# A change to a kernel

A Trainium2 kernel in raw Bass. Each change is traced through the code before it is run; then its result is given, and at the end why.

## The inputs

From the reference program:

~~~python
kernel_name = 'mk_recurrent_d1_jaxref_r2_9886c4'
_drawn_inputs = setup_inputs
def setup_inputs(seed: int=0):
    np.random.seed(seed)
    _w = jnp.asarray
    def _L0_attn_setup():
        import jax, jax.numpy as jnp
        import numpy as np
        D_MODEL = 512
        NUM_HEADS = 16
        HEAD_DIM = D_MODEL // NUM_HEADS
        THETA = 10000.0
        B, T = (4, 1024)
        def _cos_sin(seq_len, head_dim, theta):
            freqs = 1.0 / theta ** (jnp.arange(0, head_dim, 2, dtype=jnp.float32) / head_dim)
            t = jnp.arange(seq_len, dtype=jnp.float32)
            angles = jnp.outer(t, freqs)
            return jnp.concatenate([jnp.cos(angles), jnp.sin(angles)], axis=-1)
        def _apply_rope(x, cos_sin):
            x1 = x[..., 0::2]
            x2 = x[..., 1::2]
            half = x.shape[-1] // 2
            cos = cos_sin[:, :half]
            sin = cos_sin[:, half:]
            out = jnp.stack([x1 * cos - x2 * sin, x1 * sin + x2 * cos], axis=-1)
            return out.reshape(x.shape)
        key = jax.random.key(seed)
        k1, k2, k3 = jax.random.split(key, 3)
        x = jax.random.normal(k1, (B, T, D_MODEL), dtype=jnp.float32)
        W_qkv = jax.random.normal(k2, (3 * D_MODEL, D_MODEL), dtype=jnp.float32) * D_MODEL ** (-0.5)
        W_out = jax.random.normal(k3, (D_MODEL, D_MODEL), dtype=jnp.float32) * D_MODEL ** (-0.5)
        return {'x': x, 'W_qkv': W_qkv, 'W_out': W_out}
    _L0_attn_in = _L0_attn_setup()
    def _L0_ffn_setup():
        import jax, jax.numpy as jnp
        import numpy as np
        EMBED = 512
        NUM_EXPERTS = 8
        TOP_K = 2
        key = jax.random.key(seed)
        ks = jax.random.split(key, 6)
        scale = EMBED ** (-0.5)
        return {'x': jax.random.normal(ks[0], (4, 2048, EMBED), jnp.float32), 'router_w': jax.random.normal(ks[1], (EMBED, NUM_EXPERTS), jnp.float32) * scale, 'router_b': jnp.zeros((NUM_EXPERTS,), jnp.float32), 'we_gate': jax.random.normal(ks[2], (NUM_EXPERTS, EMBED, EMBED), jnp.float32) * scale, 'we_up': jax.random.normal(ks[3], (NUM_EXPERTS, EMBED, EMBED), jnp.float32) * scale, 'we_down': jax.random.normal(ks[4], (NUM_EXPERTS, EMBED, EMBED), jnp.float32) * scale}
    _L0_ffn_in = _L0_ffn_setup()
    _d = {'L0_attn_x': _L0_attn_in['x'], 'L0_attn_W_qkv': _L0_attn_in['W_qkv'], 'L0_attn_W_out': _L0_attn_in['W_out'], 'L0_ffn_router_w': _L0_ffn_in['router_w'], 'L0_ffn_router_b': _L0_ffn_in['router_b'], 'L0_ffn_we_gate': _L0_ffn_in['we_gate'], 'L0_ffn_we_up': _L0_ffn_in['we_up'], 'L0_ffn_we_down': _L0_ffn_in['we_down']}
    _x0 = _d['L0_attn_x']
    _d['L0_attn_x'] = jax.random.normal(jax.random.fold_in(jax.random.key(seed), 1), (4, 2048, 512), dtype=_x0.dtype)
    del _x0
    return _d
def setup_inputs(seed=0):
    import zlib
    import numpy as np
    out = dict(_drawn_inputs(seed))
    spreads = {'L0_ffn_router_b': (0.0, 0.643)}
    factors = {}
    for name, (base, spread) in spreads.items():
        noise = np.random.default_rng([zlib.crc32(name.encode()), seed]).standard_normal(out[name].shape)
        drawn = base * np.exp(spread * noise) if base else spread * noise
        out[name] = jnp.asarray(drawn.astype(out[name].dtype))
    for name, factor in factors.items():
        out[name] = (out[name] * factor).astype(out[name].dtype)
    return out
~~~

## The kernel

This version passes the check below. Parts that the changes do not touch are left out, as marked.

~~~python
import concourse.bass as bass
from concourse import mybir
from contextlib import ExitStack
B, T, D = 4, 2048, 512
H, DH = 16, 32
E = 8
P = 128
NTOK = B * T
KD = D // P
CH = 512
TPC = CH // P
NCH = NTOK // CH
CPB = T // CH
NT = NTOK // P
QUAD = P // DH
NG = H // QUAD
NIT = B * NG
BLK = 256
# ... lines 19 to 25 left out
UP = 1
PASSES = ((0, 0), (0, 1), (1, 0))
def build(nc, x, wqkvT, woutT, rwT, rb, wg, wu, wd, cos, sin, cmask, cmaskT, identb, ident, cst, out):
# ... lines 29 to 31 left out
    def dram(name, shape, dt):
        return nc.dram_tensor(name, shape, dt, kind="Internal").ap()
# ... lines 34 to 40 left out
    def scope(ctx, stage, sems=None):
        def sb(name, shape, dt):
            return ctx.enter_context(nc.sbuf_tensor(f"{stage}_{name}", shape, dt))
        def ps(name):
            return ctx.enter_context(nc.psum_tensor(f"{stage}_{name}", [P, 512], f32))
        def sem(name):
            s = ctx.enter_context(nc.semaphore(f"{stage}_{name}"))
            if sems is not None:
                sems.append(s)
            return s
        return sb, ps, sem
    with top:
        sb, _, _ = scope(top, "kept")
# ... lines 54 to 64 left out
def project(nc, scope, x, wqkvT, rwT, rb, cos, sin, ident, ident_sb, logits, qk_d, v_d, xn_d):
# ... lines 66 to 68 left out
    with ExitStack() as ctx:
        sems = []
        sb, ps, sem = scope(ctx, "project", sems)
# ... lines 72 to 76 left out
        with ExitStack() as c2:
            sb2, _, sem2 = scope(c2, "split")
# ... lines 79 to 84 left out
            def _(sp):
# ... lines 86 to 92 left out
            def _(dve):
# ... lines 94 to 118 left out
        tp = [ps(f"transposed{n}") for n in range(2)]
        qkp = [ps(f"qk_half{n}") for n in range(4)]
        vp = [ps(f"v_psum{n}") for n in range(2)]
# ... lines 122 to 141 left out
        def _(sp):
            for s in sems:
                sp.sem_inc(s, UP)
            for c in range(2):
                sp.dma_start(xin[c][:, :, :], rows(x, c)).then_inc(x_in[c], 16)
            with sp.Fori(0, B) as b:
                for c, j, _, _ in chunks(b):
                    sp.wait_ge(normed, (c + 1) * TPC + UP)
                    sp.sem_inc(moved_on, 1)
                    sp.dma_start(xin[j % 2][:, :, :], rows(x, c + 2)).then_inc(x_in[j % 2], 16)
                    for r in range(NPAIR):
                        q, m = c * NPAIR + r, r % 2
                        sp.wait_ge(r_hi, q * 2 + 2 + UP)
                        sp.sem_inc(moved_on, 1)
                        sp.wait_ge(r_lo[0], q + 1 + UP)
                        sp.sem_inc(moved_on, 1)
                        sp.wait_ge(r_lo[1], q + 1 + UP)
                        sp.sem_inc(moved_on, 1)
# ... lines 160 to 169 left out
        def _(dve):
            nc.vector.memset(eps[:, :], EPS).then_inc(eps_set, 1)
            def statistics(c, b, j):
# ... lines 173 to 177 left out
                dve.sem_inc(passed, 1)
                for t in range(TPC):
                    nc.vector.bn_aggr(mv[:, n, t, :], stats[:, n, t, :]).then_inc(agg, 1)
            def normalise(c, b, j, first=False):
# ... lines 182 to 188 left out
                for t in range(TPC):
                    nc.vector.tensor_scalar(xn[n][:, t, :], xin[n][:, t, :], mv[:, n, t, 0:1],
                                            rstd[:, n, t:t + 1], ALU.subtract, ALU.mult).then_inc(normed, 1)
# ... lines 192 to 205 left out
            with dve.Fori(0, B) as b:
                for c, j, b1, j1 in chunks(b):
# ... lines 208 to 211 left out
                    for r in range(NPAIR):
                        q, m = c * NPAIR + r, r % 2
                        dve.wait_ge(rots, (q - 1 if r else q) * 2 + UP)
                        for h, factors in ((0, (cs, sn)), (1, (sn, cs))):
                            dve.wait_ge(qk_full, q * 2 + h + 1 + UP)
                            for half in range(2):
                                nc.vector.tensor_tensor(prod[:, m, h, half, :], qkp[2 * m + h][:, :],
                                                        factors[half], ALU.mult).then_inc(prods, 1)
# ... lines 220 to 229 left out
        def _(pool):
            with pool.Fori(0, B) as b:
                for c, j, _, _ in chunks(b):
                    for r in range(NPAIR):
# ... lines 234 to 241 left out
                        nc.gpsimd.tensor_tensor(rot[:, 1, :], prod[:, m, 0, 1, :], prod[:, m, 1, 1, :],
                                                ALU.add).then_inc(rots, 1)
# ... lines 244 to 247 left out
        def _(act):
# ... lines 249 to 294 left out
        def _(pe):
            def turn(c, j, k):
# ... lines 297 to 302 left out
                for t in range(TPC):
                    last = nc.tensor.transpose(tp[k % 2][:, t * P:(t + 1) * P],
                                               xn[j % 2][:, t, k * P:(k + 1) * P], ident_sb[:, :])
                last.then_inc(tr, 1)
            for k in range(KD):
                turn(0, 0, k)
            with pe.Fori(0, B) as b:
                for c, j, b1, j1 in chunks(b):
# ... lines 311 to 313 left out
                    for t in range(TPC):
                        pe.wait_ge(v_cp, c * TPC + max(0, t - 1) + UP)
                        for m, (k, (a, w2)) in enumerate([(k, p) for k in range(KD) for p in PASSES]):
                            last = nc.tensor.matmul(vp[t % 2][:, :], xT[n][a][:, k, t * P:(t + 1) * P],
                                                    w[w2][:, k, 2 * D:3 * D], start=m == 0, stop=m == 3 * KD - 1)
                        last.then_inc(v_full, 1)
                    pe.wait_ge(v_cp, c * TPC + TPC - 1 + UP)
                    for m, (k, (a, w2)) in enumerate([(k, p) for k in range(KD) for p in PASSES]):
                        last = nc.tensor.matmul(vp[0][0:E, :], rw[w2][:, k, :], xT[n][a][:, k, :],
                                                start=m == 0, stop=m == 3 * KD - 1)
                    last.then_inc(rt_full, 1)
                    for r in range(NPAIR):
                        for h in range(2):
                            pe.wait_ge(prods, (c * NPAIR + (r - 1 if r >= 2 else 0)) * 4 + UP)
                            col = (2 * r + h) * P
                            for m, (k, (a, w2)) in enumerate([(k, p) for k in range(KD) for p in PASSES]):
                                last = nc.tensor.matmul(qkp[2 * (r % 2) + h][:, :], w[w2][:, k, col:col + P],
                                                        xT[n][a][:, k, :], start=m == 0, stop=m == 3 * KD - 1)
                            last.then_inc(qk_full, 1)
                            if (r, h) == (0, 1):
                                pe.wait_ge(lt_cp, c + 1 + UP)
                                pe.sem_inc(passed, 1)
                                for u in range(TPC):
                                    last = nc.tensor.transpose(vp[0][:, u * E:(u + 1) * E],
                                                               lt[:, n, u * P:(u + 1) * P], ident_sb[0:E, 0:E])
                                last.then_inc(rt_full, 1)
# ... lines 340 to 365 left out
def route(nc, scope, cst, ident_sb, logits, pos, wts, padpos, blk_e):
    f32 = mybir.dt.float32
    ALU, ACT, AX = mybir.AluOpType, mybir.ActivationFunctionType, mybir.AxisListType.X
    with ExitStack() as ctx:
        sb, ps, sem = scope(ctx, "route")
# ... lines 371 to 395 left out
        be = sb("block_expert", [1, NBLK], f32)
        cnt = ps("count_psum")
# ... lines 398 to 404 left out
        def _(sp):
# ... lines 406 to 408 left out
        def _(dve):
# ... lines 410 to 417 left out
            for n, src in enumerate((logits, m3)):
# ... lines 419 to 421 left out
                link(v.scalar_tensor_tensor(out=t3[:, :, :], in0=t3[:, :, :], scalar=-float(E), in1=iota,
                                            op0=ALU.mult, op1=ALU.add))
                link(v.tensor_reduce(idx[:, :], t3[:, :, :], AX, ALU.min))
                link(v.tensor_scalar(idx[:, :], idx[:, :], float(E), None, ALU.add))
                first = idx[:, :].rearrange("p (t o) -> p t o", o=1).to_broadcast([P, NT, E])
                link(v.tensor_tensor(hot[n][:, :, :], iota, first, ALU.is_equal))
                if n == 0:
                    link(v.scalar_tensor_tensor(out=m3[:, :, :], in0=hot[0][:, :, :], scalar=-3.0e38,
                                                in1=logits[:, :, :], op0=ALU.mult, op1=ALU.add))
# ... lines 431 to 433 left out
            link(v.tensor_scalar(wts[:, 1, :], ex[:, :], 1.0, None, ALU.add))
            link(v.reciprocal(wts[:, 0, :], wts[:, 1, :]))
            link(v.tensor_tensor(wts[:, 1, :], ex[:, :], wts[:, 0, :], ALU.mult))
            link(v.tensor_tensor(both[:, :, :].rearrange("p e t -> p t e"), hot[0][:, :, :], hot[1][:, :, :],
                                 ALU.add))
            link(v.tensor_tensor_scan(upto[:, :, :].rearrange("p e t -> p (e t)"), cs[:, C_RUN:C_LESS],
                                      both[:, :, :].rearrange("p e t -> p (e t)"), 0.0, ALU.mult, ALU.add))
# ... lines 441 to 446 left out
            link(v.tensor_reduce(nb[:, :], over[:, :, :], AX, ALU.add))
            link(v.tensor_tensor_scan(nbe[:, :], ones[:, 0:E], nb[:, :], 0.0, ALU.mult, ALU.add))
            link(v.tensor_tensor(start[:, :], nbe[:, :], nb[:, :], ALU.subtract))
            link(v.tensor_scalar(start[:, :], start[:, :], float(BLK), None, ALU.mult))
            link(v.tensor_tensor(row[:, :, :], upto[:, :, :], both[:, :, :], ALU.subtract))
            link(v.tensor_tensor(rest[:, :], start[:, :], cnt[:, 0:E], ALU.add))
            link(v.tensor_tensor(row[:, :, :], row[:, :, :], per_expert(rest[:, :], NT), ALU.add))
            for n in range(2):
                link(v.tensor_tensor(t3[:, :, :], hot[n][:, :, :], row[:, :, :].rearrange("p e t -> p t e"),
                                     ALU.mult))
                link(v.tensor_reduce(posf[:, n, :], t3[:, :, :], AX, ALU.add))
            link(v.tensor_copy(pos[:, :, :], posf[:, :, :]))
            link(v.tensor_scalar(pad[:, :], nb[:, :], float(BLK), None, ALU.mult))
            link(v.tensor_tensor(pad[:, :], pad[:, :], tot[:, :], ALU.subtract))
            link(v.tensor_scalar(rest[:, :], pad[:, :], -1.0, float(BLK), ALU.mult, ALU.add))
            link(v.tensor_tensor_scan(rest_to[:, :], ones[:, 0:E], rest[:, :], 0.0, ALU.mult, ALU.add))
            link(v.tensor_tensor(tail[:, :], rest_to[:, :], rest[:, :], ALU.subtract))
            link(v.tensor_tensor(tail[:, :], tail[:, :], pad[:, :], ALU.subtract))
            link(v.tensor_scalar(rest[:, :], nbe[:, :], float(BLK), None, ALU.mult))
            link(v.tensor_scalar(tail[:, :], tail[:, :], rest[:, E - 1:E], None, ALU.add))
            link(v.tensor_tensor(start[:, :], start[:, :], tot[:, :], ALU.add))
            r2 = cs[:, C_ROW:C_BLK].rearrange("p (o h) -> p o h", o=1).to_broadcast([P, E, 2])
            link(v.tensor_tensor(used[:, :, :], per_expert(pad[:, :], 2), r2, ALU.is_gt))
            link(v.tensor_tensor(inside[:, :, :], per_expert(start[:, :], 2), r2, ALU.add))
            link(v.tensor_tensor(outside[:, :, :], per_expert(tail[:, :], 2), r2, ALU.add))
            link(v.tensor_tensor(inside[:, :, :], inside[:, :, :], outside[:, :, :], ALU.subtract))
            link(v.tensor_tensor(inside[:, :, :], inside[:, :, :], used[:, :, :], ALU.mult))
            link(v.tensor_tensor(inside[:, :, :], inside[:, :, :], outside[:, :, :], ALU.add))
# ... lines 475 to 478 left out
            link(v.tensor_reduce(be[:, :], bc[:, :, :], AX, ALU.add))
# ... lines 480 to 482 left out
        def _(act):
# ... lines 484 to 486 left out
        def _(pe):
# ... lines 488 to 540 left out
def attend(nc, scope, qk_d, v_d, xn_d, attn_d, xs_d, cmask, cmaskT, identb, cst, ident_sb, pos, padpos):
# ... lines 542 to 545 left out
    SR, TR, PR, AR = 3, 3, 12, 4
# ... lines 547 to 549 left out
    at, count = {}, {}
    for step in first + [step for step in plan if step[1] < len(units)]:
        ring = {"S": "s", "M": "t", "T": "t", "F": "t"}.get(step[0])
        for key in (step[0], ring):
            if key:
                at[key, step] = count.get(key, 0)
                count[key] = at[key, step] + 1
# ... lines 557 to 562 left out
    with ExitStack() as ctx:
        sems = []
        sb, ps, sem = scope(ctx, "attend", sems)
# ... lines 566 to 587 left out
        sp_ = [ps(f"s_psum{n}") for n in range(SR)]
        tp_ = [ps(f"t_psum{n}") for n in range(TR)]
        o_ps, z_ps = ps("o_psum"), ps("z_psum")
        cst_in, set_up = sem("constants_in"), sem("set_up")
        kv_in, q_in = [sem(f"kv_in{n}") for n in range(2)], [sem(f"q_in{n}") for n in range(2)]
        s_full, s_used = sem("s_full"), sem("s_used")
# ... lines 594 to 603 left out
        def after(it, per, step, key):
            return it * per + at[key, step] + 1 + UP
# ... lines 606 to 608 left out
        def _(sp):
            for s in sems:
                sp.sem_inc(s, UP)
            sp.sem_inc(ot_done, CPB)
# ... lines 613 to 632 left out
            with sp.Fori(0, NIT // 2) as i:
                for n in range(2):
                    it = 2 * i + n
                    nxt = (it + 1) % NIT
                    for c in range(CPB):
                        last = ("T", units.index((c, QUAD - 1)), TPC * (c + 1) - 1)
                        sp.wait_ge(t_full, after(it, NTS, last, "t"))
                        sp.sem_inc(moved_on, 1)
                        if c == 1:
                            sp.wait_ge(v_done, it * NV + UP)
                            sp.sem_inc(moved_on, 1)
# ... lines 644 to 646 left out
                        sp.sem_inc(moved_on, 1)
# ... lines 648 to 653 left out
        def sum_of_pair(index):
            _, n, k = next(s for s in plan if s[0] == "A" and at["A", s] == index)
            return "Z", n, k
        @block.gpsimd
        def _(pool):
            nc.gpsimd.memset(zero[:, :], 0.0).then_inc(zeroed, 1)
            pool.wait_ge(zeroed, 1 + UP)
            with pool.Fori(0, NIT) as it:
                for step in plan:
                    kind, n, k = step
                    if kind == "A":
                        a, b = at["T", ("T", n, 2 * k)], at["T", ("T", n, 2 * k + 1)]
                        mine = at["A", step]
# ... lines 667 to 672 left out
                        nc.gpsimd.tensor_tensor(pair[:, mine % AR, :], pt[:, a % PR, :], pt[:, b % PR, :], ALU.add)\
                            .then_inc(paired, 1)
                    elif kind == "O":
# ... lines 676 to 678 left out
                        nc.gpsimd.tensor_tensor(ot[:, n, :], of[:, :], zf[:, n, :], ALU.mult).then_inc(ot_done, 1)
                    elif kind == "X":
# ... lines 681 to 688 left out
                        elif phase == 1:
                            pool.wait_ge(idx_in, it * (FT + 1) + n // 4 + 2 + UP)
                            pool.wait_ge(x_in, (tile + 1) * 16)
                            pool.sem_inc(passed, 1)
# ... lines 693 to 700 left out
                        elif phase == 3:
                            pool.wait_ge(sc_out, (tile + 1) * 32)
                            pool.sem_inc(passed, 1)
                            if n == 3:
                                pool.wait_ge(pads_out, (it + 1) * 16)
                                pool.sem_inc(passed, 1)
        @block.vector
        def _(dve):
# ... lines 709 to 714 left out
            def run(base, part):
                for it, step in steps(base, part):
                    kind, n, k = step
                    if kind == "S":
# ... lines 719 to 721 left out
                        dve.wait_ge(s_full, after(it, NS, step, "s"))
                        nc.vector.tensor_reduce(mx[:, n % 2, t, piece:piece + 1], sp_[at["s", step] % SR][:, 0:w],
# ... lines 724 to 736 left out
                        nc.vector.tensor_scalar(parts[:, :, KQ], m4[:, n % 2, :], -1.0, None, ALU.mult)\
                            .then_inc(m_hi, 1)
                        dve.wait_ge(m_hi, done)
                        nc.vector.scalar_tensor_tensor(out=rest[:, n % 2, :], in0=m4[:, n % 2, :], scalar=-1.0,
                                                       in1=parts[:, :, KQ], op0=ALU.mult, op1=ALU.subtract)\
# ... lines 742 to 755 left out
        def _(act):
            def run(base, part):
                for it, step in steps(base, part):
                    kind, n, k = step
                    c = units[n][0]
                    if kind == "T":
                        nv = at["T", step]
                        off = max(0, k - TPC * c) * P
                        before = next((s for s in plan if s[0] == "T" and at["T", s] == nv - PR), None)
                        if before is None:
                            act.wait_ge(z_done, it * NZ + UP)
                        else:
                            _, bn, bk = before
# ... lines 769 to 775 left out
                        nc.scalar.activation(pt[:, nv % PR, 0:CH - off], tp_[at["t", step] % TR][:, 0:CH - off],
                                             ACT.Exp, scale=SCALE).then_inc(t_used, 1)
                    elif kind == "M":
                        c, h = units[n]
                        act.wait_ge(t_full, after(it, NTS, step, "t"))
                        nc.scalar.activation(qt[c % 2][KQ:KM, h, :], tp_[at["t", step] % TR][KQ:KM, :], ACT.Copy)\
                            .then_inc(t_used, 1)
                    elif kind == "F":
                        act.wait_ge(ot_done, (it + 1) * CPB + n + UP)
                        act.wait_ge(t_full, after(it, NTS, step, "t"))
                        nc.scalar.activation(of[:, :], tp_[at["t", step] % TR][:, :], ACT.Copy).then_inc(t_used, 1)
# ... lines 787 to 795 left out
                    elif kind == "C":
# ... lines 797 to 800 left out
                        for t in range(TPC):
                            cols = slice(t * P, (t + 1) * P)
                            last = nc.scalar.activation(zf[h * DH:(h + 1) * DH, c, cols],
                                                        z_ps[t * DH:(t + 1) * DH, cols], ACT.Copy)
                        last.then_inc(z_cp, 1)
# ... lines 806 to 809 left out
        def _(pe):
            pe.wait_ge(cst_in, 4 * 16 + UP)
            pe.wait_ge(set_up, 6 + UP)
            def run(turns, half, part):
                for kind, n, k in part:
# ... lines 815 to 819 left out
                    if kind == "S":
# ... lines 821 to 826 left out
                        pe.wait_ge(s_used, ring_free(it, NS, at["s", step], SR))
                        dst = sp_[at["s", step] % SR]
# ... lines 829 to 831 left out
                        nc.tensor.matmul(dst[:, 0:w], qt[c % 2][0:KQ, h, t * P:(t + 1) * P],
                                         kk[0:KQ, h, piece * CH:piece * CH + w], start=piece < c, stop=True,
                                         skip_group_check=True).then_inc(s_full, 1)
                    elif kind == "M":
                        pe.wait_ge(m_done, it * NU + n + 1 + UP)
                        pe.wait_ge(t_used, ring_free(it, NTS, at["t", step], TR))
                        for t in range(TPC):
                            last = nc.tensor.matmul(tp_[at["t", step] % TR][:, t * P:(t + 1) * P],
                                                    mneg[n % 2][:, t, :], idb[:, :], start=True, stop=True)
                        last.then_inc(t_full, 1)
                    elif kind == "T":
                        if k == 0:
                            pe.wait_ge(t_used, after(it, NTS, ("M", n, 0), "t"))
                        pe.wait_ge(t_used, ring_free(it, NTS, at["t", step], TR))
                        off = max(0, k - TPC * c) * P
                        dst = tp_[at["t", step] % TR]
# ... lines 848 to 854 left out
                    elif kind == "V":
# ... lines 856 to 864 left out
                        nc.tensor.matmul(dst[g * DH:(g + 1) * DH, off:CH], vv[:, k, h * DH:(h + 1) * DH],
                                         pt[:, at["T", ("T", n, k)] % PR, 0:CH - off], start=c > 0 and k < QUAD,
                                         stop=k >= TPC * (c + 1) - QUAD, skip_group_check=True)\
                            .then_inc(v_done, 1)
                    elif kind == "Z":
                        dst = z_ps
                        npair = 2 * c
                        if k < npair:
                            pe.wait_ge(paired, after(it, NA, ("A", n, k), "A"))
                            off, src = 0, pair[:, at["A", ("A", n, k)] % AR, :]
                        else:
                            kb = k - npair + TPC * c
                            off = (k - npair) * P
                            src = pt[:, at["T", ("T", n, kb)] % PR, :]
                        if k == 0:
                            pe.wait_ge(z_cp, it * NU + n + UP)
                        for t in range(off // P, TPC):
                            g, cols = slice(t * DH, (t + 1) * DH), slice(t * P, (t + 1) * P)
                            last = nc.tensor.matmul(dst[g, cols], ones[:, :], src[:, t * P - off:(t + 1) * P - off],
                                                    start=k == 0, stop=k == sums_of(n) - TPC + t,
                                                    skip_group_check=True)
                        last.then_inc(z_done, 1)
                    elif kind == "F":
                        pe.wait_ge(o_cp, it * NU + (n + 1) * QUAD + UP)
                        pe.wait_ge(t_used, ring_free(it, NTS, at["t", step], TR))
                        for hh in range(QUAD):
                            last = nc.tensor.matmul(tp_[at["t", step] % TR][hh * DH:(hh + 1) * DH, :], sel[:, :],
                                                    o_ev[:, hh, :], start=True, stop=True)
                        last.then_inc(t_full, 1)
# ... lines 894 to 897 left out
def experts(nc, scope, wg, wu, wd, xs_d, ys_d, ident_sb, blk_e):
# ... lines 899 to 903 left out
    with ExitStack() as ctx:
        sems = []
        sb, ps, sem = scope(ctx, "experts", sems)
# ... lines 907 to 910 left out
        gate = [sb(f"gate{n}", [P, BLK], f32) for n in range(2)]
# ... lines 912 to 914 left out
        tps = [ps(f"x_psum{n}") for n in range(2)]
        gps, ups = [ps(f"gate_psum{n}") for n in range(2)], [ps(f"up_psum{n}") for n in range(2)]
        yps = [ps(f"y_psum{n}") for n in range(2)]
# ... lines 918 to 927 left out
        def _(sp):
            for s in sems:
                sp.sem_inc(s, UP)
# ... lines 931 to 940 left out
            with sp.Fori(0, NBLK // 2) as i:
                for n in range(2):
# ... lines 943 to 945 left out
                    sp.sem_inc(moved_on, 1)
                    load_rows(nxt, 1 - n)
                    for m in range(3):
                        sp.wait_ge(w_lo, b * PARTS + (m + 1) * KD + UP)
                        sp.sem_inc(moved_on, 1)
# ... lines 951 to 974 left out
        def _(pool):
# ... lines 976 to 983 left out
        def _(dve):
# ... lines 985 to 987 left out
            with dve.Fori(0, NBLK // 2) as i:
                for n in range(2):
                    b = 2 * i + n
                    dve.wait_ge(h_lo, b * KD + UP)
                    for f in range(KD):
                        dve.wait_ge(g_act, b * KD + f + 1 + UP)
                        nc.vector.tensor_tensor(hid[:, f, :], ups[f % 2][:, 0:BLK], gate[f % 2][:, :], ALU.mult)\
# ... lines 995 to 1003 left out
        def _(act):
# ... lines 1005 to 1007 left out
            with act.Fori(0, NBLK // 2) as i:
                for n in range(2):
                    b = 2 * i + n
                    act.wait_ge(y_full, b * RT + UP)
                    for f in range(KD):
                        act.wait_ge(gu, b * KD + f + 1 + UP)
                        nc.scalar.activation(gate[f % 2][:, :], gps[f % 2][:, 0:BLK], ACT.Silu).then_inc(g_act, 1)
                        if f < KD - 1:
                            high_part(act, b + 1, 1 - n, f * PPF)
                        act.wait_ge(h_mul, b * KD + f + 1 + UP)
                        nc.scalar.activation(hp[n][0][:, f, :], hid[:, f, :], ACT.Copy).then_inc(h_hi, 1)
                        if f < KD - 1:
                            for q in range(f * PPF + 1, (f + 1) * PPF):
                                high_part(act, b + 1, 1 - n, q)
                        if f == KD - 2:
                            rows_high(act, b + 1, 1 - n)
                    for q in range(PARTS - PPF, PARTS):
                        high_part(act, b + 1, 1 - n, q)
                    act.wait_ge(y_out[n], i * 16 + UP)
                    for t in range(RT):
                        act.wait_ge(y_full, b * RT + t + 1 + UP)
                        nc.scalar.activation(y[n][:, t, :], yps[t % 2][:, :], ACT.Copy).then_inc(y_cp, 1)
                    act.wait_ge(y_cp, (b + 1) * RT + UP)
                    act.dma_start(ys_d[bass.ds(b * BLK, BLK), :].rearrange("(t p) d -> p t d", p=P), y[n][:, :, :])\
                       .then_inc(y_out[n], 16)
            for n in range(2):
                act.wait_ge(y_out[n], NBLK // 2 * 16 + UP)
        @block.tensor
        def _(pe):
            def turn(b, n, count):
                pe.wait_ge(x_in[n], count * 16 + UP)
                pe.wait_ge(x_lo, b * 2 + UP)
                for k in range(KD):
                    for t in range(RT):
                        col = (k % 2) * BLK + t * P
                        last = nc.tensor.transpose(tps[k // 2][:, col:col + P],
                                                   xr[n][:, t, k * P:(k + 1) * P], ident_sb[:, :])
                    if k % 2:
                        last.then_inc(tr, 1)
            turn(0, 0, 1)
            with pe.Fori(0, NBLK // 2) as i:
                for n in range(2):
                    b = 2 * i + n
                    pe.wait_ge(x_lo, (b + 1) * 2 + UP)
                    pe.wait_ge(w_lo, b * PARTS + 2 * KD + UP)
                    for f in range(KD):
                        pe.wait_ge(h_mul, b * KD + (f - 1 if f >= 2 else 0) + UP)
                        for m, dst in ((0, gps[f % 2]), (1, ups[f % 2])):
                            for s, (k, (a, w2)) in enumerate([(k, p) for k in range(KD) for p in PASSES]):
                                last = nc.tensor.matmul(dst[:, 0:BLK], wp[n][w2][:, m, k, f * P:(f + 1) * P],
                                                        xT[n][a][:, k, :], start=s == 0, stop=s == 3 * KD - 1)
                        last.then_inc(gu, 1)
                        if f == KD - 2:
                            turn(b + 1, 1 - n, i + 1 + n)
                    pe.wait_ge(w_lo, (b + 1) * PARTS + UP)
                    pe.wait_ge(y_cp, b * RT + UP)
                    for ks in (range(KD - 1), range(KD - 1, KD)):
                        for t in range(RT):
                            for k in ks:
                                if t == 0:
                                    pe.wait_ge(h_lo, b * KD + k + 1 + UP)
                                for s, (a, w2) in enumerate(PASSES):
                                    last = nc.tensor.matmul(yps[t][:, :], hp[n][a][:, k, t * P:(t + 1) * P],
                                                            wp[n][w2][:, 2, k, :], start=k == 0 and s == 0,
                                                            stop=k == KD - 1 and s == len(PASSES) - 1)
                            if k == KD - 1:
                                last.then_inc(y_full, 1)
def combine(nc, scope, x, woutT, attn_d, ys_d, pos, wts, out):
    f32, i32 = mybir.dt.float32, mybir.dt.int32
    ALU, ACT = mybir.AluOpType, mybir.ActivationFunctionType
    with ExitStack() as ctx:
        sems = []
        sb, ps, sem = scope(ctx, "combine", sems)
        sem0 = scope(ctx, "combine_pool")[2]
        wo = sb("wo", [P, NG, D], f32)
        at = [sb(f"attn_chunk{n}", [P, NG, CH], f32) for n in range(2)]
        xr = [sb(f"x_chunk{n}", [P, TPC, D], f32) for n in range(2)]
        y1 = [sb(f"first_choice{n}", [P, TPC, D], f32) for n in range(2)]
        y2 = [sb(f"second_choice{n}", [P, TPC, D], f32) for n in range(2)]
        gate = [sb(f"moe_gate{n}", [P, TPC, D], f32) for n in range(2)]
# ... lines 1088 to 1094 stand in the diff
        idx, got = sem("index_copied"), [sem0(f"gathered{n}") for n in range(2)]
        wt_cp, y_w, mix, act_d, s_full, s_mul, add = (sem("weights_copied"), sem("weighted"), sem("mixed"), sem("gated"),
                                                      sem("s_full"), sem("s_times_gate"), sem("added"))
# ... lines 1098 to 1113 stand in the diff
                                 .rearrange("g p t -> p g t")).then_inc(in_[n], 16)
                    sp.dma_start(xr[n][:, :, :], x[bass.ds(c * CH, CH), :].rearrange("(t p) d -> p t d", p=P))\
                      .then_inc(in_[n], 16)
        @block.gpsimd
        def _(pool):
# ... lines 1119 to 1125 stand in the diff
                    for t in range(TPC):
                        for m, y in ((0, y1), (1, y2)):
                            nc.gpsimd.indirect_dma_start(y[n][:, t, :], None, ys_d[:, :],
                                                         bass.IndirectOffsetOnAxis(ap=ix[n][:, m, t:t + 1], axis=0),
                                                         bounds_check=NSLOT - 1).then_inc(got[n], 16)
        @block.vector
        def _(dve):
            with dve.Fori(0, NCH // 2) as i:
                for n in range(2):
                    c = 2 * i + n
                    nc.vector.tensor_copy(wt[n][:, :, :], wts[:, :, bass.ds(c * TPC, TPC)]).then_inc(wt_cp, 1)
                    dve.wait_ge(wt_cp, c + 1 + UP)
                    dve.wait_ge(got[n], (i + 1) * 2 * TPC * 16)
                    for t in range(TPC):
                        nc.vector.tensor_scalar(y1[n][:, t, :], y1[n][:, t, :], wt[n][:, 0, t:t + 1], None,
                                                ALU.mult).then_inc(y_w, 1)
                    for t in range(TPC):
                        dve.wait_ge(y_w, c * TPC + t + 1 + UP)
                        nc.vector.scalar_tensor_tensor(out=gate[n][:, t, :], in0=y2[n][:, t, :],
                                                       scalar=wt[n][:, 1, t:t + 1], in1=y1[n][:, t, :],
                                                       op0=ALU.mult, op1=ALU.add).then_inc(mix, 1)
                    dve.wait_ge(in_[n], (i + 1) * 32 + UP)
# ... lines 1148 to 1158 stand in the diff
        def _(act):
            with act.Fori(0, NCH // 2) as i:
# ... lines 1161 to 1169 stand in the diff
                act.wait_ge(o_out[n], NCH // 2 * 16 + UP)
        @block.tensor
        def _(pe):
            pe.wait_ge(w_in, 16 + UP)
            with pe.Fori(0, NCH // 2) as i:
# ... lines 1175 to 1184 stand in the diff
           L0_ffn_we_up, L0_ffn_we_down):
    import ml_dtypes
    import numpy as np
    from concourse import bacc
    from concourse.bass_utils import run_bass_kernel_spmd
    def arr(a):
        return np.asarray(a)
    wt = arr(L0_attn_W_qkv).T
    qk = wt[:, :2 * D].reshape(D, 2, 2, H // 2, DH // 2, 2).transpose(0, 1, 2, 5, 3, 4).reshape(D, 2 * D)
    wqkvT = np.ascontiguousarray(np.concatenate([qk, wt[:, 2 * D:]], axis=1))
    freqs = (1.0 / np.float32(10000.0) ** (np.arange(0, DH, 2, dtype=np.float32) / np.float32(DH))).astype(np.float32)
    angles = np.outer(np.arange(T, dtype=np.float32), freqs).astype(np.float32)
    cos = np.ascontiguousarray(np.tile(np.cos(angles).T, (H // 2, 1)))
    sin = np.ascontiguousarray(np.tile(np.sin(angles).T, (H // 2, 1)))
    r = np.arange(P)
    bf = ml_dtypes.bfloat16
    arrays = {
        "x": arr(L0_attn_x).reshape(NTOK, D),
        "wqkvT": wqkvT,
        "woutT": np.ascontiguousarray(arr(L0_attn_W_out).T),
        "rwT": arr(L0_ffn_router_w),
        "rb": arr(L0_ffn_router_b).reshape(E, 1),
        "wg": arr(L0_ffn_we_gate),
        "wu": arr(L0_ffn_we_up),
        "wd": arr(L0_ffn_we_down),
        "cos": cos,
        "sin": sin,
        "cmask": np.where(r[None, :] > r[:, None], NEG, 0).astype(bf),
        "cmaskT": np.where(r[:, None] > r[None, :], NEG, 0).astype(bf),
        "identb": np.eye(P).astype(bf),
        "ident": np.eye(P, dtype=np.float32),
        "cst": constants(),
    }
    nc = bacc.Bacc("TRN2", target_bir_lowering=False, num_devices=1)
    args, maps = [], {}
    for name, a in arrays.items():
        maps["in_" + name] = a
        args.append(nc.dram_tensor("in_" + name, a.shape, mybir.dt.from_np(a.dtype), kind="ExternalInput").ap())
    res = nc.dram_tensor("out_rows", (NTOK, D), mybir.dt.float32, kind="ExternalOutput").ap()
    build(nc, *args, res)
    r = run_bass_kernel_spmd(nc, [maps], core_ids=[0])
    return r.results[0]["out_rows"].reshape(B, T, D)
~~~

## The check

Each version is built for the chip and then run in the instruction-level simulator with its race detector on. The run must end, and the outputs must be finite and agree with the reference within bounds. A version can fail by a data race, a semaphore race, a deadlock, NaN or inf, wrong values, a read of memory that it has not written, or a refusal by the build. The simulator fills memory that was never written with NaN and refuses most reads of bytes that still belong to an earlier tile.

## Change 1, to the kernel above

~~~diff
--- before.py
+++ after.py
@@ -1088,7 +1088,7 @@
         res = [sb(f"result{n}", [P, TPC, D], f32) for n in range(2)]
         ix = [sb(f"row_index{n}", [P, 2, TPC], i32) for n in range(2)]
         wt = [sb(f"weights{n}", [P, 2, TPC], f32) for n in range(2)]
-        sps = [ps(f"s_psum{n}") for n in range(TPC)]
+        sps = [ps(f"s_psum{n}") for n in range(2 * TPC)]
         w_in = sem("wo_in")
         in_ = [sem(f"chunk_in{n}") for n in range(2)]
         passed = sem("passed")
@@ -1098,16 +1098,23 @@
         o_out = [sem(f"out_stored{n}") for n in range(2)]
         moved_on = sem("moved_on")
         block = ctx.enter_context(nc.Block())
+        per_tile = (mix, s_full, s_mul, add)
+        def tiles(c, t=TPC - 1):
+            return (c + 1) * TPC + t + 1 + UP
+        def free(c):
+            return c * TPC + UP
         @block.sync
         def _(sp):
             for s in sems:
                 sp.sem_inc(s, UP)
+            for s in per_tile:
+                sp.sem_inc(s, TPC)
             sp.dma_start(wo[:, :, :], woutT.rearrange("(k p) o -> p k o", p=P)).then_inc(w_in, 16)
             with sp.Fori(0, NCH // 2) as i:
                 for n in range(2):
                     c = 2 * i + n
-                    sp.wait_ge(s_full, (c - n if n == 0 else c - 1) * TPC + UP)
-                    sp.wait_ge(add, (c - n if n == 0 else c - 1) * TPC + UP)
+                    sp.wait_ge(s_full, free(c))
+                    sp.wait_ge(add, free(c))
                     sp.sem_inc(moved_on, 1)
                     batch, at_t = c // CPB, (c % CPB) * CH
                     sp.dma_start(at[n][:, :, :], attn_d[bass.ds(batch * NG, NG), :, bass.ds(at_t, CH)]
@@ -1119,7 +1126,7 @@
             with pool.Fori(0, NCH // 2) as i:
                 for n in range(2):
                     c = 2 * i + n
-                    pool.wait_ge(mix, (c - n if n == 0 else c - 1) * TPC + UP)
+                    pool.wait_ge(mix, free(c))
                     nc.gpsimd.tensor_copy(ix[n][:, :, :], pos[:, :, bass.ds(c * TPC, TPC)]).then_inc(idx, 1)
                     pool.wait_ge(idx, c + 1 + UP)
                     pool.sem_inc(passed, 1)
@@ -1148,11 +1155,11 @@
                     dve.wait_ge(o_out[n], i * 16 + UP)
                     for t in range(TPC):
                         dve.wait_ge(act_d, c * TPC + t + 1 + UP)
-                        dve.wait_ge(s_full, c * TPC + t + 1 + UP)
-                        nc.vector.tensor_tensor(res[n][:, t, :], sps[t][:, :], gate[n][:, t, :], ALU.mult)\
+                        dve.wait_ge(s_full, tiles(c, t))
+                        nc.vector.tensor_tensor(res[n][:, t, :], sps[n * TPC + t][:, :], gate[n][:, t, :], ALU.mult)\
                             .then_inc(s_mul, 1)
                     for t in range(TPC):
-                        dve.wait_ge(s_mul, c * TPC + t + 1 + UP)
+                        dve.wait_ge(s_mul, tiles(c, t))
                         nc.vector.tensor_tensor(res[n][:, t, :], res[n][:, t, :], xr[n][:, t, :], ALU.add)\
                             .then_inc(add, 1)
         @block.scalar
@@ -1161,9 +1168,9 @@
                 for n in range(2):
                     c = 2 * i + n
                     for t in range(TPC):
-                        act.wait_ge(mix, c * TPC + t + 1 + UP)
+                        act.wait_ge(mix, tiles(c, t))
                         nc.scalar.activation(gate[n][:, t, :], gate[n][:, t, :], ACT.Silu).then_inc(act_d, 1)
-                    act.wait_ge(add, (c + 1) * TPC + UP)
+                    act.wait_ge(add, tiles(c))
                     act.dma_start(out[bass.ds(c * CH, CH), :].rearrange("(t p) d -> p t d", p=P), res[n][:, :, :])\
                        .then_inc(o_out[n], 16)
             for n in range(2):
@@ -1175,10 +1182,10 @@
                 for n in range(2):
                     c = 2 * i + n
                     pe.wait_ge(in_[n], (i + 1) * 32 + UP)
+                    pe.wait_ge(s_mul, free(c))
                     for t in range(TPC):
-                        pe.wait_ge(s_mul, c * TPC + UP)
                         for k in range(NG):
-                            last = nc.tensor.matmul(sps[t][:, :], at[n][:, k, t * P:(t + 1) * P], wo[:, k, :],
+                            last = nc.tensor.matmul(sps[n * TPC + t][:, :], at[n][:, k, t * P:(t + 1) * P], wo[:, k, :],
                                                     start=k == 0, stop=k == NG - 1)
                         last.then_inc(s_full, 1)
 def kernel(L0_attn_x, L0_attn_W_qkv, L0_attn_W_out, L0_ffn_router_w, L0_ffn_router_b, L0_ffn_we_gate,
~~~

### Trace

1. Hunks in order.
   - `sps` grows from TPC=4 to 8 PSUM tensors.
   - `per_tile = (mix, s_full, s_mul, add)` is defined, with `tiles(c,t) = (c+1)*4+t+2` and `free(c) = 4c+1`.
   - SP adds 4 to each of those four semaphores, after the loop that adds UP=1 to every semaphore in `sems`.
   - SP's waits on `s_full` and `add` become `free(c)`. Pool's wait on `mix` becomes `free(c)`.
   - DVE's waits on `s_full` and `s_mul` become `tiles(c,t)`, and its PSUM operand becomes `sps[n*TPC+t]`.
   - ACT's waits on `mix` and `add` become `tiles`.
   - PE waits `s_mul >= free(c)` once per chunk and writes `sps[n*TPC+t]`.

2. PSUM space. Each `ps` tensor is [128,512] fp32, which is 2 KiB per partition and so one bank. Eight take 16 KiB, and the PSUM page of the Trainium skill gives exactly 8 banks. The printed `combine` lines make no other `ps` call, the kept scope takes only `sb`, and earlier stages allocate inside their own ExitStack. It fits with nothing to spare. Indices run n=0: 0..3 and n=1: 4..7, all in range.

3. Bias arithmetic. With k real increments done, each biased semaphore holds 5+k once both SP adds have landed. `tiles(c,t)=4c+t+6` means k >= 4c+t+1, which is tile t of chunk c finished. `free(c)=4c+1` means k >= 4c-4, which is chunks 0..c-2 finished. Values: c=0 waits for 1, c=1 for 5, c=2 for 9, c=15 for 61. At c=2, 9 requires k=4, so chunk 0 is complete. At c=15, 61 requires k=56, so chunks 0..13 are complete.

4. Are the PSUM banks safe? PE at c=2 writes banks 0..3 after `s_mul >= 9`, which means four multiplies of chunk 0 completed. DVE may then be reading banks 4..7 for chunk 1, which are different banks. DVE reads bank t of chunk 2 only after `s_full >= tiles(2,t)=14+t`, that is 9+t real matmul groups. PE moves to other banks for chunk 3, and returns to 0..3 at c=4 only after `s_mul >= 17`, which is k=12. The wait hoisted out of the t loop covers the same four banks, so no collision remains.

5. SBUF inputs. SP reloads `at[n]` and `xr[n]` at c after `s_full` and `add` reach `free(c)`. PE's reads of `at[n]` and DVE's adds from `xr[n]` in chunk c-2 are then complete. Two loads can now be in flight, but they use `in_[0]` and `in_[1]` separately. For one n the next load needs the preceding chunk of that n consumed, so `(i+1)*32+UP` stays exact.

6. Gather buffers. Pool overwrites `ix[n]` and `y1[n]`, `y2[n]` after chunk c-2 was mixed. That mix followed `got[n]` at its full count, so the earlier gathers had finished reading `ix[n]` and writing the rows. Each `got[n]` has only one chunk in flight. Closed for c >= 2.

7. Outputs. `res[n]` is rewritten only after `o_out[n] >= i*16+UP`. `gate[n]` is rewritten at c after DVE itself waited for chunk c-2's `s_mul`. ACT stores after `add >= tiles(c) = 4c+9`, which is all four adds. These close.

8. Can anything deadlock at startup? The c=0 waits need 1 and SP supplies it. The c=1 waits need 5 and SP supplies 1+4 before its DMAs. PE starts after `w_in >= 17`. ACT's first wait, `mix >= 6`, needs both SP adds and one real mix. No cycle appears.

9. Is the added +4 ordered against the other increments and the waits?
   - For `s_full`, PE's first increment follows `w_in >= 16+UP`. The `wo` DMA supplying that count is issued on SP after both loops, so both SP adds come first.
   - `s_mul` and `add` increments follow `s_full` and the input load, so they are ordered too.
   - SP's own c=1 waits follow its own adds.

10. `mix` is different. Pool at c=0 waits `mix >= 1`, which the UP add alone meets. Pool then copies indices, waits `idx >= 2`, and issues eight gathers. None of these depends on the second SP loop: the `idx` increment needed from SP is in the first loop. DVE then passes `wt_cp >= 2` (first loop), `got[0] >= 128` (Pool's gathers) and `y_w >= 2` and up, and increments `mix` four times. Its `in_[0]` wait, the first that implies SP issued its DMAs, stands after those four increments.

11. Pool at c=1 now waits `mix >= 5`. That can be met by SP's 1+4, or by SP's 1 plus DVE's four increments of chunk 0 while SP's +4 is still pending. No printed line orders the +4 before this wait or before DVE's increments. Two different sets of increments from two engines can meet one wait.

12. Was this ambiguity present before? The old Pool wait at c=1 was `(c-1)*TPC+UP = 1`, met only by UP, as DVE's first mix depends on Pool's c=0 pass. Old `y_w` waits were also safe: SP adds UP to `y_w` before `mix`, and Pool's `mix >= 1` plus the gathers carries that order to DVE. The ambiguity is therefore new.

13. Does it damage data? If DVE's four arrive first, Pool passes later than needed. ACT's `mix >= 6` cannot be met without the +4, because DVE stops at `in_[0]` before chunk 1. The values stay right on either order. By c=2 the +4 is ordered, since a fifth DVE mix needs SP's DMAs.

14. Weighing. Banks, slots, values and progress all hold. The only fault found is the unordered bias on `mix`: Pool's c=1 wait for 5 has two possible sources. A detector that follows ordering rather than arrival time should report it, although SP's add would in practice arrive long before the gathers end. The forecast is a semaphore race on `mix`; the doubt is whether a harmless ambiguity is reported.

Verdict before the run: it fails with a semaphore race (chance of passing: 42 in 100).

### Result

The version failed with a semaphore race.

~~~text
SemaphoreRace: DVE (I-13065) increments semaphore 197:combine_mixed from 8 to 9 and is not ordered after Pool (I-13643)'s wait for it >= 5, which can be met by SP (I-12855) (incremented it to 5) and also by this update: on hardware the wait may pass after either.
~~~

## Trying a fix

Steps 10 and 11 found it: DVE's fourth `mix` increment (8 to 9) competes with SP's update to 5 for Pool's c=1 wait for 5. The bias must become one indivisible increment, so that Pool's c=0 wait orders all of it; the same form serves all of `per_tile`.

~~~diff
--- before.py
+++ after.py
@@ -1107,7 +1107,5 @@
         def _(sp):
             for s in sems:
-                sp.sem_inc(s, UP)
-            for s in per_tile:
-                sp.sem_inc(s, TPC)
+                sp.sem_inc(s, UP + TPC if any(s is m for m in per_tile) else UP)
             sp.dma_start(wo[:, :, :], woutT.rearrange("(k p) o -> p k o", p=P)).then_inc(w_in, 16)
             with sp.Fori(0, NCH // 2) as i:
~~~

Pool's c=0 wait for 1 can now pass only after SP's single +5, which also meets the c=1 wait. The gathers carry that order to DVE, so its increments all follow the one counted. Totals and thresholds stay as they were, and startup still has its counts. The remaining risk is a second race or bank conflict in the new overlap that this fault hid; the counts of steps 3 to 7 speak against it. Chance of passing: 88 in 100.

The patched version passed the check.

The run confirms that the race is gone; the patched version was not run on a chip. The patch cures the fault, gives up no bank or overlap of the change, and leaves no such slip at another printed place. "The bias must become one indivisible increment" is too strong: a wait by Pool for `mix` at TPC + UP = 5 before its first gathers would order the bias too. That variant was not tried.

## Why change 1 failed

The rule is a settled point about waits for at least a count: an increment that the wait did not count races only when it is ordered neither after the wait nor after the increments that the wait counted.

Before the change Pool's second wait was for `(c - 1) * TPC + UP` = 1. It counted UP alone, which Pool's first pass had already ordered before any mix.

By the code, a chip would be unharmed by the failing version (not run). On either order Pool's chunk 1 touches the n=1 buffers, which nothing in `combine` has used before, and no later wait on `mix` can be met without the +4. The late order only makes Pool wait longer.

The trace in hindsight. The forecast was right, and steps 10 and 11 decided it.

Steps 3 and 12 hold when recounted: `tiles` = 4c+t+6, `free` = 4c+1, 61 at c=15 gives k = 56, and the old second Pool wait was 1. The patched version keeps these thresholds and passes, which agrees with the other counts of the trace. The "now" of step 5 is wrong as far as it means something new: with the old waits SP could already issue the loads of both chunks of a pair together, since at c=2 and at c=3 alike it waited for 2 * TPC + UP = 9. The safety that the step concludes does not rest on this.

Step 14 doubted whether a harmless ambiguity is reported. The result settles that it is. Its remark that SP's add would arrive long before the gathers end is a guess that no run measured. Step 13's claim that values stay right was not run, but it follows from the waits.

To carry over. When a semaphore gets an extra starting bias in a separate increment, check whether real increments from another engine could fill a wait before that bias lands, including waits meant to pass at once in the first trips. Check each biased semaphore apart, since the line that orders the bias for one (here `w_in` for `s_full`) may not stand before the first increments of another.
